# Rebalanced split-tile counts, subtract shares and hi/lo ring depth in the adjacency product of a fused graph layer with layer norm

A Trainium2 kernel in raw Bass, reviewed for correctness before it was run.

## The reference

~~~python
import numpy as np
import jax
import jax.numpy as jnp
def _softmax(x, axis=-1):
    return jax.nn.softmax(x, axis=axis)
def _gelu(x):
    return jax.nn.gelu(x, approximate=True)
def _silu(x):
    return jax.nn.silu(x)
def _sigmoid(x):
    return jax.nn.sigmoid(x)
def _layernorm(x, axis=-1, eps=1e-05):
    m = jnp.mean(x, axis=axis, keepdims=True)
    v = jnp.var(x, axis=axis, keepdims=True)
    return (x - m) / jnp.sqrt(v + eps)
def _scatter_add(tgt, idx, src, axis=0):
    return tgt.at[idx].add(src)
def _segment_sum(src, seg, n):
    return jax.ops.segment_sum(src, seg, n)
kernel_name = 'mk_adj_resnorm_d1_adj_r2_32e0d1'
def setup_inputs(seed: int=0):
    np.random.seed(seed)
    _w = jnp.asarray
    def _rec_inputs():
        import jax
        import jax.numpy as jnp
        _gk = jax.random.key(seed)
        x = -8.776e-05 + 1 * jax.random.normal(jax.random.fold_in(_gk, 1), (8192, 128), jnp.float32)
        _a = jax.random.bernoulli(jax.random.fold_in(_gk, 2), 0.000244141, (8192, 8192))
        _a = jnp.logical_or(_a, jnp.eye(8192, dtype=bool))
        _af = _a.astype(jnp.float32)
        _af = _af * jax.random.uniform(jax.random.fold_in(_gk, 3), (8192, 8192), jnp.float32, 0.05, 1)
        adj = _af
        return (x, adj)
    x, adj = _rec_inputs()
    def _L0_gnn_setup():
        import jax, jax.numpy as jnp
        import numpy as np
        N = 10000
        D = 128
        F = 128
        K = F // 8
        key = jax.random.key(seed)
        k1, k2, k3, k4, k5 = jax.random.split(key, 5)
        h = jax.random.normal(k1, (N, D), dtype=jnp.float32)
        adj = jax.random.uniform(k2, (N, N), dtype=jnp.float32)
        W1 = jax.random.normal(k3, (D, K), dtype=jnp.float32) * 0.05
        W2 = jax.random.normal(k4, (K, D, F), dtype=jnp.float32) * 0.05
        b = jax.random.normal(k5, (K, F), dtype=jnp.float32) * 0.05
        return {'h': h, 'adj': adj, 'W1': W1, 'W2': W2, 'b': b}
    _L0_gnn_all = _L0_gnn_setup()
    _L0_gnn_in = {k: v for k, v in _L0_gnn_all.items() if k in ('W1', 'W2', 'b')}
    del _L0_gnn_all
    return {'x': x, 'adj': adj, 'L0_gnn_W1': _L0_gnn_in['W1'], 'L0_gnn_W2': _L0_gnn_in['W2'], 'L0_gnn_b': _L0_gnn_in['b']}
def reference(x, adj, L0_gnn_W1, L0_gnn_W2, L0_gnn_b):
    import jax
    import jax.numpy as jnp
    def _L0_gnn_ref(h, adj, W1, W2, b):
        import jax, jax.numpy as jnp
        import numpy as np
        N = 10000
        D = 128
        F = 128
        K = F // 8
        node = h @ W1
        hw = jnp.einsum('nc,kcf->nkf', h, W2)
        x = jnp.einsum('nk,nkf->nf', node, hw)
        x = adj @ x
        x = x + node @ b
        return jax.nn.relu(x)
    x = _layernorm(x + _L0_gnn_ref(x, adj, L0_gnn_W1, L0_gnn_W2, L0_gnn_b), axis=-1)
    return x
_drawn_inputs = setup_inputs
def setup_inputs(seed=0):
    import zlib
    import numpy as np
    out = dict(_drawn_inputs(seed))
    spreads = {}
    factors = {}
    for name, (base, spread) in spreads.items():
        noise = np.random.default_rng([zlib.crc32(name.encode()), seed]).standard_normal(out[name].shape)
        drawn = base * np.exp(spread * noise) if base else spread * noise
        out[name] = jnp.asarray(drawn.astype(out[name].dtype))
    for name, factor in factors.items():
        out[name] = (out[name] * factor).astype(out[name].dtype)
    return out
~~~

## The kernel before

This version passed the check below.

~~~python
from contextlib import ExitStack
import concourse.bass as bass
from concourse import mybir
F32 = mybir.dt.float32
F32R = mybir.dt.float32r
ALU = mybir.AluOpType
ACT = mybir.ActivationFunctionType
P = 128
SQ = 32
NG = P // SQ
ROWS = 512
RG = ROWS // SQ
QT = ROWS // P
COLS = 1024
GC = COLS // NG
TC = COLS // P
HT = TC // 2
SPLITS = (5, 6, 5, 6, 5, 6, 5, 6)
LO_POOL = (4, 5, 4, 4, 4, 5, 4, 4)
SPLIT = max(SPLITS)
WHOLE = min(SPLITS)
ARING = 4
TRING = 2
SRING = 8
EPS = 1e-05
def graph_norm_kernel(nc, x, adj, W1, W2, b, out):
    N, D = x.shape
    K, _, F = W2.shape
    CH = N // COLS
    NB = N // ROWS
    KB = 512 // F
    KG = K // KB
    ORDER = (0, 2, 1, 3)
    KA = K // 2
    KV = K - KA
    HIS = 1 + (SPLIT > WHOLE)
    LOS = 1 + HIS
    SUMS = 2
    FOLDS = 2
    assert D == P and F == P and N % COLS == 0 and NB % 2 == 0
    LO_DVE = tuple(n - m for n, m in zip(SPLITS, LO_POOL))
    assert KG == len(ORDER) and KA == 8 and len(SPLITS) == CH == len(LO_POOL)
    assert (2 * sum(SPLITS)) % SRING == 0 and CH % ARING == 0 and CH % TRING == 0
    def count(per_chunk, blk, c):
        if c < 0:
            blk, c = blk - 1, c + CH
        return sum(per_chunk) * blk + sum(per_chunk[:c])
    def place(par, c, t):
        return (sum(SPLITS) * par + sum(SPLITS[:c]) + t) % SRING
    adj_v = adj.rearrange("(n r i) (c g j) -> n c g i r j", r=RG, i=SQ, c=CH, g=NG)
    x_cols = x.rearrange("(c g t i) d -> c g i t d", g=NG, t=TC, i=SQ)
    x_rows = x.rearrange("(n q p) d -> n p q d", q=QT, p=P)
    out_rows = out.rearrange("(n q p) d -> n p q d", q=QT, p=P)
    node_dram = nc.dram_tensor("node_transposed", [K, N], F32).ap()
    node_store_v = node_dram.rearrange("k (c g h i) -> c h k g i", g=NG, h=2, i=HT * SQ)
    node_load_v = node_dram.rearrange("k (n i) -> n k i", i=ROWS)
    with ExitStack() as ctx:
        def sem(name):
            return ctx.enter_context(nc.semaphore(name))
        def sb(name, shape, dtype=F32, scope=ctx):
            return scope.enter_context(nc.sbuf_tensor(name, shape, dtype))
        a_ring = sb("a_ring", [P, ARING, RG, GC])
        mix_hi = sb("mix_hi", [P, CH, SPLIT, F], F32R)
        mix_lo = sb("mix_lo", [P, CH, SPLIT, F], F32R)
        mix_f32 = sb("mix_f32", [P, CH, TC - WHOLE, F])
        b_sb = sb("b_sb", [K, F])
        ones = sb("ones", [P, P])
        ident = sb("ident", [P, P])
        eps_sb = sb("eps_sb", [P, 1])
        nodeT = sb("nodeT", [K, 2, NG, HT * SQ])
        node_blk = sb("node_blk", [K, ROWS])
        x_blk = sb("x_blk", [P, QT, D])
        relu_sb = sb("relu_sb", [P, ROWS])
        y_sb = sb("y_sb", [P, QT, F])
        o_sb = sb("o_sb", [P, QT, F])
        stats = sb("stats", [P, QT, 6])
        mv = sb("mv", [P, QT, 2])
        std = sb("std", [P, QT])
        rstd = sb("rstd", [P, QT])
        with ExitStack() as early:
            w2_hi = sb("w2_hi", [P, K, F], F32R, early)
            w2_lo = sb("w2_lo", [P, K, F], F32R, early)
            w1_sb = sb("w1_sb", [P, K], scope=early)
            xc = sb("xc", [P, 2, HT, D], scope=early)
            xT = sb("xT", [P, 2, HT, P], scope=early)
            xT_hi = sb("xT_hi", [P, 2, HT, P], F32R, early)
            xT_lo = sb("xT_lo", [P, 2, HT, P], F32R, early)
            node = sb("node", [P, 2, HT, K], scope=early)
            scaled = sb("scaled", [P, 2, KA, F], scope=early)
            w2_sb = scaled[:].rearrange("p s k f -> p (s k) f")
            folded_sum = sb("folded_sum", [P, 2, 2, F], scope=early)
            part = sb("part", [P, 2, 2, F], scope=early)
            mix_raw = sb("mix_raw", [P, WHOLE, F], scope=early)
        hi_ring = sb("hi_ring", [P, SRING, ROWS], F32R)
        lo_ring = sb("lo_ring", [P, SRING, ROWS], F32R)
        t_ring = [sb(f"t_ring{s}", [P, TC, ROWS]) for s in reversed(range(TRING))][::-1]
        bank = [ctx.enter_context(nc.psum_tensor(f"bank{i}", [P, 512], F32)) for i in range(7)]
        acc = bank[0:2]
        prod = bank[0:4]
        turned_x = bank[4]
        node_ps = bank[5]
        nodeT_ps = bank[6]
        turned_o = bank[6]
        w1_in = sem("w1_in")
        w2_in = sem("w2_in")
        ones_set = sem("ones_set")
        ident_set = sem("ident_set")
        w2_hi_done = sem("w2_hi_done")
        w2_lo_done = sem("w2_lo_done")
        x_in = [sem(f"x_in{h}") for h in range(2)]
        x_turned = sem("x_turned")
        xT_copied = sem("xT_copied")
        xT_hi_done = sem("xT_hi_done")
        xT_lo_done = sem("xT_lo_done")
        node_done = sem("node_done")
        nodeT_copied = sem("nodeT_copied")
        node_copied = sem("node_copied")
        node_stored = [sem(f"node_stored{h}") for h in range(2)]
        prod_done = sem("prod_done")
        scaled_done = sem("scaled_done")
        folded = sem("folded")
        added = sem("added")
        summed = sem("summed")
        mix_lo_done = sem("mix_lo_done")
        mix_hi_done = sem("mix_hi_done")
        a_in = [sem(f"a_in{s}") for s in range(ARING)]
        transposed = sem("transposed")
        hi_done = sem("hi_done")
        lo_pool = sem("lo_pool")
        lo_dve = sem("lo_dve")
        native_used = sem("native_used")
        split_used = sem("split_used")
        node_in = sem("node_in")
        xb_in = sem("xb_in")
        acc_done = sem("acc_done")
        relu_done = sem("relu_done")
        o_turned = sem("o_turned")
        y_done = sem("y_done")
        stats_done = sem("stats_done")
        mv_done = sem("mv_done")
        std_done = sem("std_done")
        rstd_done = sem("rstd_done")
        normed = sem("normed")
        out_stored = sem("out_stored")
        UPC = 2
        def load_adj(eng, blk, c, groups):
            s = c % ARING
            for g in groups:
                eng.dma_start(a_ring[SQ * g:SQ * (g + 1), s], adj_v[blk, c, g]).then_inc(a_in[s], 16)
        def load_x_chunk(eng, c):
            for h in range(2):
                for g in range(NG):
                    eng.dma_start(xc[SQ * g:SQ * (g + 1), h],
                                  x_cols[c, g, :, HT * h:HT * (h + 1), :]).then_inc(x_in[h], 16)
        def next_chunk(blk, c):
            return (blk, c + ARING) if c + ARING < CH else (blk + 1, c + ARING - CH)
        TILES = TC * CH
        block = ctx.enter_context(nc.Block())
        @block.sync
        def _(sp):
            load_x_chunk(sp, 0)
            sp.dma_start(w1_sb[:], W1).then_inc(w1_in, 16)
            sp.dma_start(w2_sb, W2.rearrange("k c f -> c k f")).then_inc(w2_in, 16)
            sp.dma_start(b_sb[:], b).then_inc(w2_in, 16)
            def store_node(c, h):
                sp.wait_ge(nodeT_copied, 2 * c + h + 1)
                sp.dma_start(node_store_v[c, h], nodeT[:, h]).then_inc(node_stored[h], 16)
            def turn_over(c):
                sp.wait_ge(x_turned, 2 * c)
                load_x_chunk(sp, c)
                for h in range(2):
                    store_node(c - 1, h)
            turn_over(1)
            for c in range(ARING):
                load_adj(sp, 0, c, (0, 1))
            with sp.Fori(2, CH) as c:
                turn_over(c)
            for h in range(2):
                store_node(CH - 1, h)
            for h in range(2):
                sp.wait_ge(node_stored[h], 16 * CH)
            def store_out(blk):
                sp.wait_ge(normed, blk + 1)
                sp.dma_start(out_rows[blk], o_sb[:]).then_inc(out_stored, 16)
            def step(blk, par, first, last):
                for c in range(CH):
                    if not (last and c + ARING >= CH):
                        sp.wait_ge(transposed, UPC * (CH * blk + c + 1))
                        load_adj(sp, *next_chunk(blk, c), (0, 1))
                    if c == 4:
                        sp.wait_ge(acc_done, blk)
                        sp.dma_start(node_blk[:], node_load_v[blk]).then_inc(node_in, 16)
                    if c == 6:
                        sp.wait_ge(y_done, blk)
                        sp.dma_start(x_blk[:], x_rows[blk]).then_inc(xb_in, 16)
                    if c == CH - 1 and not (first and par == 0):
                        store_out(blk - 1)
            for par in range(2):
                step(par, par, True, False)
            with sp.Fori(1, NB // 2 - 1) as pair:
                for par in range(2):
                    step(2 * pair + par, par, False, False)
            for par in range(2):
                step(NB - 2 + par, par, False, par == 1)
            store_out(NB - 1)
            sp.wait_ge(out_stored, 16 * NB)
        @block.gpsimd
        def _(pool):
            nc.gpsimd.memset(eps_sb[:], EPS)
            nc.gpsimd.memset(ones[:], 1.0).then_inc(ones_set, 1)
            pool.wait_ge(ones_set, 1)
            nc.gpsimd.affine_select(out=ident[:], in_=ones[:], compare_op=ALU.is_equal, fill=0.0, base=0,
                                    pattern=[[-1, P]], channel_multiplier=1).then_inc(ident_set, 1)
            def lo_of_x(c, h, first):
                u = 2 * c + h
                pool.wait_ge(xT_hi_done, u + 1)
                if not first:
                    pool.wait_ge(prod_done, KG * HT * (u - 1))
                nc.gpsimd.tensor_tensor(xT_lo[:, h], xT[:, h], xT_hi[:, h], ALU.subtract).then_inc(xT_lo_done, 1)
            def fold(c, t, first):
                tile = TC * c + t
                par = t % 2
                sc = scaled[:, par]
                pool.wait_ge(scaled_done, KA * (tile + 1))
                nc.gpsimd.tensor_tensor(sc[:, 0:4], sc[:, 0:4], sc[:, 4:8], ALU.add).then_inc(folded, 1)
                pool.wait_ge(folded, FOLDS * tile + 1)
                if not (first and t < 2):
                    pool.wait_ge(summed, SUMS * (tile - 1))
                nc.gpsimd.tensor_tensor(folded_sum[:, par], sc[:, 0:2], sc[:, 2:4], ALU.add).then_inc(folded, 1)
            def lo_of_mix(c, t0, t1):
                pool.wait_ge(mix_hi_done, HIS * c + 1)
                nc.gpsimd.tensor_tensor(mix_lo[:, c, t0:t1], mix_raw[:, t0:t1], mix_hi[:, c, t0:t1],
                                        ALU.subtract).then_inc(mix_lo_done, 1)
            def lo_of_whole(c):
                pool.wait_ge(mix_hi_done, HIS * (c + 1))
                nc.gpsimd.tensor_tensor(mix_lo[:, c, WHOLE:SPLIT], mix_f32[:, c, 0:SPLIT - WHOLE],
                                        mix_hi[:, c, WHOLE:SPLIT], ALU.subtract).then_inc(mix_lo_done, 1)
            def fold_chunk(c, first, last):
                for t in range(TC):
                    if t % HT == 1 and not (last and t > HT):
                        h = 1 - t // HT
                        lo_of_x(c + t // HT, h, first and h == 1)
                    fold(c, t, first)
                    if t == TC - 2:
                        lo_of_mix(c, 0, 2)
                lo_of_mix(c, 2, WHOLE)
                if SPLIT > WHOLE:
                    lo_of_whole(c)
            lo_of_x(0, 0, True)
            fold_chunk(0, True, False)
            with pool.Fori(1, CH - 1) as c:
                fold_chunk(c, False, False)
            fold_chunk(CH - 1, False, True)
            pool.wait_ge(summed, SUMS * TILES)
            pool.wait_ge(mix_lo_done, LOS * CH)
            def step(blk, par, first):
                for c in range(CH):
                    for t in range(LO_POOL[c]):
                        i = count(SPLITS, blk, c) + t
                        s = place(par, c, t)
                        pool.wait_ge(hi_done, i + 1)
                        if not (first and i < SRING):
                            pool.wait_ge(split_used, i - SRING + 1)
                        nc.gpsimd.tensor_tensor(lo_ring[:, s], t_ring[c % TRING][:, t], hi_ring[:, s],
                                                ALU.subtract).then_inc(lo_pool, 1)
            for par in range(2):
                step(par, par, True)
            with pool.Fori(1, NB // 2) as pair:
                for par in range(2):
                    step(2 * pair + par, par, False)
        @block.scalar
        def _(act):
            def copy_x(c, h, first):
                u = 2 * c + h
                act.wait_ge(x_turned, u + 1)
                if not first:
                    act.wait_ge(prod_done, KG * HT * (u - 1))
                    act.wait_ge(xT_lo_done, u - 1)
                nc.scalar.copy(xT[:, h].rearrange("p t n -> p (t n)"), turned_x[:]).then_inc(xT_copied, 1)
            def hi_of_x(c, h):
                act.wait_ge(xT_copied, 2 * c + h + 1)
                nc.scalar.copy(xT_hi[:, h], xT[:, h]).then_inc(xT_hi_done, 1)
            def copy_node(c, h, first):
                u = 2 * c + h
                act.wait_ge(node_done, u + 1)
                if not first:
                    act.wait_ge(scaled_done, KA * HT * (u - 1))
                    act.wait_ge(added, KV * HT * (u - 1))
                nc.scalar.copy(node[:, h].rearrange("p t k -> p (t k)"),
                               node_ps[:, 0:HT * K]).then_inc(node_copied, 1)
            def copy_nodeT(c, h, first):
                act.wait_ge(node_done, 2 * c + h + 1)
                if not first:
                    act.wait_ge(node_stored[h], 16 * c)
                nc.scalar.copy(nodeT[:, h].rearrange("k g (t i) -> k t g i", t=HT),
                               nodeT_ps[0:K, :].rearrange("k (t g i) -> k t g i", t=HT, g=NG)
                               ).then_inc(nodeT_copied, 1)
            def hi_of_mix(c):
                act.wait_ge(summed, SUMS * (TC * c + WHOLE))
                nc.scalar.copy(mix_hi[:, c, 0:WHOLE], mix_raw[:]).then_inc(mix_hi_done, 1)
            def hi_of_whole(c):
                act.wait_ge(summed, SUMS * (TC * c + SPLIT))
                nc.scalar.copy(mix_hi[:, c, WHOLE:SPLIT], mix_f32[:, c, 0:SPLIT - WHOLE]).then_inc(mix_hi_done, 1)
            def scale_bank(c, t, q, first):
                tile = TC * c + t
                h, par = t // HT, t % 2
                if t % HT == 0:
                    act.wait_ge(node_copied, 2 * c + h + 1)
                if first and t == 0:
                    act.wait_ge(w2_lo_done, KG)
                if not (first and t < 2):
                    act.wait_ge(folded, FOLDS * (tile - 1))
                act.wait_ge(prod_done, KG * tile + ORDER.index(q) + 1)
                for k in range(KB * q, KB * (q + 1)):
                    nc.scalar.activation(scaled[:, par, k], prod[q][:, F * (k % KB):F * (k % KB + 1)],
                                         ACT.Copy, scale=node[:, h, t % HT, k:k + 1]).then_inc(scaled_done, 1)
            def scale_chunk(c, first, last):
                for t in range(TC):
                    scale_bank(c, t, 0, first)
                    h = 1 - t // HT
                    nxt = (c + t // HT, h)
                    more = not (last and h == 0)
                    other = first and h == 1
                    if more and t % HT == 1:
                        hi_of_x(*nxt)
                    if more and t % HT == 2:
                        copy_node(*nxt, other)
                    if more and t % HT == 3:
                        copy_nodeT(*nxt, other)
                    scale_bank(c, t, 1, first)
                    if more and t % HT == 0:
                        copy_x(*nxt, other)
                    if t == WHOLE + 1:
                        hi_of_mix(c)
                    if SPLIT > WHOLE and t == TC - 1:
                        hi_of_whole(c)
            copy_x(0, 0, True)
            hi_of_x(0, 0)
            act.wait_ge(w2_in, 32)
            for q in ORDER:
                nc.scalar.copy(w2_hi[:, KB * q:KB * (q + 1)], w2_sb[:, KB * q:KB * (q + 1)]).then_inc(w2_hi_done, 1)
            copy_node(0, 0, True)
            copy_nodeT(0, 0, True)
            scale_chunk(0, True, False)
            for c in range(ARING):
                load_adj(act, 0, c, (2, 3))
            with act.Fori(1, CH - 1) as c:
                scale_chunk(c, False, False)
            scale_chunk(CH - 1, False, True)
            act.wait_ge(summed, SUMS * TILES)
            act.wait_ge(mix_lo_done, LOS * CH)
            def relu(blk, par):
                act.wait_ge(acc_done, blk + 1)
                act.wait_ge(o_turned, blk)
                nc.scalar.activation(relu_sb[:], acc[par][:], ACT.Relu).then_inc(relu_done, 1)
            def deviation(blk):
                act.wait_ge(mv_done, QT * (blk + 1))
                act.wait_ge(rstd_done, blk)
                nc.scalar.activation(std[:], mv[:, :, 1], ACT.Sqrt, bias=eps_sb[:]).then_inc(std_done, 1)
            def step(blk, par, first, last):
                for c in range(CH):
                    u = CH * blk + c
                    act.wait_ge(transposed, UPC * (u + 1))
                    if not (last and c + ARING >= CH):
                        load_adj(act, *next_chunk(blk, c), (2, 3))
                    for t in range(SPLITS[c]):
                        i = count(SPLITS, blk, c) + t
                        s = place(par, c, t)
                        if not (first and i < SRING):
                            act.wait_ge(split_used, i - SRING + 1)
                        nc.scalar.copy(hi_ring[:, s], t_ring[c % TRING][:, t]).then_inc(hi_done, 1)
                    if c == 1 and not (first and par == 0):
                        relu(blk - 1, 1 - par)
                    if c == 4 and not (first and par == 0):
                        deviation(blk - 1)
            for par in range(2):
                step(par, par, True, False)
            with act.Fori(1, NB // 2 - 1) as pair:
                for par in range(2):
                    step(2 * pair + par, par, False, False)
            for par in range(2):
                step(NB - 2 + par, par, False, par == 1)
            relu(NB - 1, 1)
            deviation(NB - 1)
        @block.vector
        def _(dve):
            def transpose(blk, c, h, first):
                if not (first and c < TRING):
                    if h == 1:
                        dve.wait_ge(hi_done, count(SPLITS, blk, c - TRING + 1))
                        dve.wait_ge(lo_pool, count(LO_POOL, blk, c - TRING + 1))
                        dve.wait_ge(lo_dve, count(LO_DVE, blk, c - TRING + 1))
                    else:
                        dve.wait_ge(native_used, CH * blk + c - TRING + 1)
                tiles = slice(SPLITS[c], TC) if h == 0 else slice(0, SPLITS[c])
                src = a_ring[:, c % ARING].rearrange("p r (t i) -> p t r i", i=SQ)[:, tiles]
                nc.vector.transpose(t_ring[c % TRING][:, tiles].rearrange("p t (r i) -> p t r i", i=SQ), src
                                    ).then_inc(transposed, 1)
            def combine(c, t, first):
                tile = TC * c + t
                h, par = t // HT, t % 2
                if not (first and t < 2):
                    dve.wait_ge(summed, SUMS * (tile - 1))
                for n in range(KV):
                    k = KA + n
                    if k % KB == 0:
                        dve.wait_ge(prod_done, KG * tile + ORDER.index(k // KB) + 1)
                    if not (first and t == 0 and n < 2):
                        dve.wait_ge(added, KV * tile + n - 1)
                    src = prod[k // KB][:, F * (k % KB):F * (k % KB + 1)]
                    factor = node[:, h, t % HT, k:k + 1]
                    dst = part[:, par, n % 2]
                    if n < 2:
                        ins = nc.vector.tensor_scalar(dst, src, factor, None, ALU.mult)
                    else:
                        ins = nc.vector.scalar_tensor_tensor(out=dst, in0=src, scalar=factor, in1=dst,
                                                             op0=ALU.mult, op1=ALU.add)
                    ins.then_inc(added, 1)
                    if not (first and t == 0):
                        last_c, last_t = (c, t - 1) if t else (c - 1, TC - 1)
                        if n == KB - 1:
                            join(last_c, last_t)
                        if n == KB + 1:
                            complete(last_c, last_t)
            def join(c, t):
                tile = TC * c + t
                dve.wait_ge(added, KV * (tile + 1))
                dve.wait_ge(folded, FOLDS * (tile + 1))
                nc.vector.tensor_tensor(part[:, t % 2], part[:, t % 2], folded_sum[:, t % 2],
                                        ALU.add).then_inc(summed, 1)
            def complete(c, t):
                dve.wait_ge(summed, SUMS * (TC * c + t) + 1)
                dst = mix_raw[:, t] if t < WHOLE else mix_f32[:, c, t - WHOLE]
                nc.vector.tensor_tensor(dst, part[:, t % 2, 0], part[:, t % 2, 1], ALU.add).then_inc(summed, 1)
            def combine_chunk(c, first, last):
                for t in range(TC):
                    if t % HT == 0:
                        dve.wait_ge(node_copied, 2 * c + t // HT + 1)
                    if t == 1 and not first:
                        dve.wait_ge(mix_lo_done, LOS * c)
                    combine(c, t, first)
                    if last and t in (2, 5):
                        if t == 2:
                            dve.wait_ge(a_in[0], 16 * NG)
                        transpose(0, 0, t // 3, True)
            for n, q in enumerate(ORDER):
                dve.wait_ge(w2_hi_done, n + 1)
                w = slice(KB * q, KB * (q + 1))
                nc.vector.tensor_tensor(w2_lo[:, w], w2_sb[:, w], w2_hi[:, w], ALU.subtract).then_inc(w2_lo_done, 1)
            combine_chunk(0, True, False)
            with dve.Fori(1, CH - 1) as c:
                combine_chunk(c, False, False)
            combine_chunk(CH - 1, False, True)
            join(CH - 1, TC - 1)
            complete(CH - 1, TC - 1)
            dve.wait_ge(summed, SUMS * TILES)
            dve.wait_ge(mix_lo_done, LOS * CH)
            def lo_parts(blk, par, c, first):
                for t in range(LO_POOL[c], SPLITS[c]):
                    i = count(SPLITS, blk, c) + t
                    s = place(par, c, t)
                    dve.wait_ge(hi_done, i + 1)
                    if not (first and i < SRING):
                        dve.wait_ge(split_used, i - SRING + 1)
                    nc.vector.tensor_tensor(lo_ring[:, s], t_ring[c % TRING][:, t], hi_ring[:, s],
                                            ALU.subtract).then_inc(lo_dve, 1)
            def finish(pair, par, stage):
                blk = 2 * pair + par
                if stage == 0:
                    dve.wait_ge(o_turned, blk + 1)
                    dve.wait_ge(xb_in, 16 * (blk + 1))
                    nc.vector.tensor_tensor(y_sb[:].rearrange("p q f -> p (q f)"), turned_o[:],
                                            x_blk[:].rearrange("p q f -> p (q f)"), ALU.add
                                            ).then_inc(y_done, 1)
                if stage == 1:
                    dve.wait_ge(y_done, blk + 1)
                    for q in range(QT):
                        nc.vector.bn_stats(stats[:, q], y_sb[:, q]).then_inc(stats_done, 1)
                if stage == 2:
                    for q in range(QT):
                        nc.vector.bn_aggr(mv[:, q], stats[:, q]).then_inc(mv_done, 1)
                if stage == 3:
                    dve.wait_ge(std_done, blk + 1)
                    nc.vector.reciprocal(rstd[:], std[:]).then_inc(rstd_done, 1)
                if stage == 4:
                    dve.wait_ge(rstd_done, blk + 1)
                    dve.wait_ge(out_stored, 16 * blk)
                    for q in range(QT):
                        ins = nc.vector.tensor_scalar(o_sb[:, q], y_sb[:, q], mv[:, q, 0:1],
                                                      rstd[:, q:q + 1], ALU.subtract, ALU.mult)
                    ins.then_inc(normed, 1)
            def before_variances(blk):
                dve.wait_ge(stats_done, QT * (blk + 1))
                dve.wait_ge(std_done, blk)
            STAGE_AT = {8: 0, 9: 1, 10: 2, 12: 3, 14: 4}
            def step(pair, par, first):
                blk = 2 * pair + par
                for c in range(CH):
                    early = first and c == 0
                    dve.wait_ge(a_in[c % ARING], 16 * NG * (CH // ARING * blk + c // ARING + 1))
                    for h in range(2):
                        stage = STAGE_AT.get(UPC * c + h)
                        if stage == 2 and not first:
                            before_variances(blk - 1)
                        if not early:
                            transpose(blk, c, h, first)
                        if stage is not None and not first:
                            finish(pair - 1 + par, 1 - par, stage)
                    if c:
                        lo_parts(blk, par, c - 1, first)
                    elif not first:
                        lo_parts(blk - 1, 1 - par, CH - 1, False)
            for par in range(2):
                step(0, par, par == 0)
            with dve.Fori(1, NB // 2) as pair:
                for par in range(2):
                    step(pair, par, False)
            lo_parts(NB - 1, 1, CH - 1, False)
            for stage in range(5):
                if stage == 2:
                    before_variances(NB - 1)
                finish(NB // 2 - 1, 1, stage)
        @block.tensor
        def _(pe):
            def turn_x(c, h):
                u = 2 * c + h
                pe.wait_ge(x_in[h], 16 * NG * (c + 1))
                pe.wait_ge(xT_copied, u)
                for t in range(HT):
                    ins = nc.tensor.transpose(turned_x[:, P * t:P * (t + 1)], xc[:, h, t], ident[:])
                ins.then_inc(x_turned, 1)
            def make_node(c, h):
                u = 2 * c + h
                pe.wait_ge(xT_copied, u + 1)
                pe.wait_ge(node_copied, u)
                pe.wait_ge(nodeT_copied, u)
                nc.tensor.matmul(nodeT_ps[0:K, :], w1_sb[:], xT[:, h].rearrange("p t n -> p (t n)"),
                                 start=True, stop=True)
                for t in range(HT):
                    ins = nc.tensor.matmul(node_ps[:, K * t:K * (t + 1)], xT[:, h, t], w1_sb[:],
                                           start=True, stop=True)
                ins.then_inc(node_done, 1)
            def products(c, t, first):
                h = t // HT
                if t % HT == 0:
                    pe.wait_ge(xT_hi_done, 2 * c + h + 1)
                    pe.wait_ge(xT_lo_done, 2 * c + h + 1)
                hi, lo = xT_hi[:, h, t % HT], xT_lo[:, h, t % HT]
                for n, q in enumerate(ORDER):
                    if first and t == 0:
                        pe.wait_ge(w2_lo_done, n + 1)
                    elif q < KG // 2:
                        pe.wait_ge(scaled_done, KA * (TC * c + t - 1) + KB * (q + 1))
                    else:
                        pe.wait_ge(added, KV * (TC * c + t - 1) + KB * (q - KG // 2 + 1))
                    w = slice(KB * q, KB * (q + 1))
                    w_hi = w2_hi[:, w].rearrange("p k f -> p (k f)")
                    w_lo = w2_lo[:, w].rearrange("p k f -> p (k f)")
                    nc.tensor.matmul(prod[q][:], lo, w_hi, start=True, stop=False)
                    nc.tensor.matmul(prod[q][:], hi, w_lo, start=False, stop=False)
                    nc.tensor.matmul(prod[q][:], hi, w_hi, start=False, stop=True).then_inc(prod_done, 1)
            def mix_chunk(c, first, last):
                for t in range(TC):
                    products(c, t, first)
                    h = 1 - t // HT
                    if not (last and h == 0):
                        if t % HT == 0:
                            turn_x(c + t // HT, h)
                        if t % HT == 1:
                            make_node(c + t // HT, h)
            pe.wait_ge(ident_set, 1)
            turn_x(0, 0)
            pe.wait_ge(w1_in, 16)
            make_node(0, 0)
            mix_chunk(0, True, False)
            with pe.Fori(1, CH - 1) as c:
                mix_chunk(c, False, False)
            mix_chunk(CH - 1, False, True)
            pe.wait_ge(summed, SUMS * TILES)
            pe.wait_ge(mix_lo_done, LOS * CH)
            def turn_result(blk):
                pe.wait_ge(relu_done, blk + 1)
                pe.wait_ge(y_done, blk)
                for q in range(QT):
                    ins = nc.tensor.transpose(turned_o[:, P * q:P * (q + 1)], relu_sb[:, P * q:P * (q + 1)],
                                              ident[:])
                ins.then_inc(o_turned, 1)
            def step(pair, par, first):
                blk = 2 * pair + par
                if not first:
                    pe.wait_ge(relu_done, blk - 1)
                sums = acc[par][:]
                for c in range(CH):
                    u = CH * blk + c
                    pe.wait_ge(transposed, UPC * u + 1)
                    for t in range(SPLITS[c], TC):
                        ins = nc.tensor.matmul(sums, mix_f32[:, c, t - WHOLE], t_ring[c % TRING][:, t],
                                               start=(c == 0 and t == SPLITS[c]), stop=False)
                    ins.then_inc(native_used, 1)
                    for t in range(SPLITS[c]):
                        s = place(par, c, t)
                        pe.wait_ge(hi_done, count(SPLITS, blk, c) + t + 1)
                        if t < LO_POOL[c]:
                            pe.wait_ge(lo_pool, count(LO_POOL, blk, c) + t + 1)
                        else:
                            pe.wait_ge(lo_dve, count(LO_DVE, blk, c) + t - LO_POOL[c] + 1)
                        nc.tensor.matmul(sums, mix_lo[:, c, t], hi_ring[:, s], start=False, stop=False)
                        nc.tensor.matmul(sums, mix_hi[:, c, t], lo_ring[:, s], start=False, stop=False)
                        nc.tensor.matmul(sums, mix_hi[:, c, t], hi_ring[:, s], start=False, stop=False
                                         ).then_inc(split_used, 1)
                    if c == 1 and not (first and par == 0):
                        turn_result(blk - 1)
                pe.wait_ge(node_in, 16 * (blk + 1))
                nc.tensor.matmul(sums, b_sb[:], node_blk[:], start=False, stop=True
                                 ).then_inc(acc_done, 1)
            for par in range(2):
                step(0, par, True)
            with pe.Fori(1, NB // 2) as pair:
                for par in range(2):
                    step(pair, par, False)
            turn_result(NB - 1)
def kernel(x, adj, L0_gnn_W1, L0_gnn_W2, L0_gnn_b):
    import numpy as np
    import concourse.bacc as bacc
    from concourse.bass_utils import run_bass_kernel_spmd
    nc = bacc.Bacc("TRN2", target_bir_lowering=False, num_devices=1)
    arrays = {"x": x, "adj": adj, "W1": L0_gnn_W1, "W2": L0_gnn_W2, "b": L0_gnn_b}
    arrays = {name: np.ascontiguousarray(a) for name, a in arrays.items()}
    ins = [nc.dram_tensor(name, a.shape, mybir.dt.from_np(a.dtype), kind="ExternalInput").ap()
           for name, a in arrays.items()]
    out = nc.dram_tensor("out", x.shape, F32, kind="ExternalOutput").ap()
    graph_norm_kernel(nc, *ins, out)
    return run_bass_kernel_spmd(nc, [arrays], core_ids=[0]).results[0]["out"]
~~~

## The change

The kernel multiplies a large adjacency matrix by mixed node features. Some 128-column tiles go through the TensorEngine natively in fp32, and the rest as hi/lo float32r pairs. The change lowers the split tiles per block from 44 to 42 and gives GpSimd an even four subtractions per chunk, with VectorE taking the remaining one or two. The hi/lo rings shrink from eight to seven slots so that two blocks (84 tiles) still map onto the ring without remainder, which also frees SBUF.

~~~diff
--- before.py
+++ after.py
@@ -14,15 +14,15 @@
 COLS = 1024
 GC = COLS // NG
 TC = COLS // P
 HT = TC // 2
-SPLITS = (5, 6, 5, 6, 5, 6, 5, 6)
-LO_POOL = (4, 5, 4, 4, 4, 5, 4, 4)
+SPLITS = (5,5,5,6,5,5,5,6)
+LO_POOL = (4,4,4,4,4,4,4,4)
 SPLIT = max(SPLITS)
 WHOLE = min(SPLITS)
 ARING = 4
 TRING = 2
-SRING = 8
+SRING = 7
 EPS = 1e-05
 def graph_norm_kernel(nc, x, adj, W1, W2, b, out):
     N, D = x.shape
     K, _, F = W2.shape
~~~

## The check

The check is the build for the chip, then a run in the instruction-level simulator with its race detector on. The run must end, and the outputs must be finite and agree with the reference within bounds. The ways it can end:

A. it passes
B. a data race: two accesses to the same memory (SBUF, PSUM or DRAM) that nothing orders, a PSUM bank conflict among them
C. a semaphore race: a wait that different increments can meet, or an increment or clear that is not ordered with a wait and can change what the wait sees
D. deadlock or hang: instructions wait on each other for ever, whether the build finds the cycle, the simulator stops, or the run times out
E. NaN or inf turns up in an output or on the way
F. wrong values: finite, but they differ from the reference by more than the check allows
G. a read of memory that was never written or still holds another tile's data, or an access out of bounds
H. the build refuses the kernel: no space, an operand or instruction that the hardware rules do not allow, or a check of the builder such as low-precision accumulation
I. the chip stops the program with an error

## The review, before the run

**Asserts and slot arithmetic.** `sum(SPLITS)` is 42 and `(2 * 42) % 7 == 0`. Both parities start at slot 0, so `place` equals the item index modulo 7. `SPLIT` and `WHOLE` stay 6 and 5, so the shapes of `mix_hi`, `mix_lo`, `mix_f32` and `mix_raw`, and `HIS` and `LOS`, are unchanged. Safe.

**Semaphore totals.** Per block, `hi_done` and `split_used` rise by 42, `lo_pool` by 32 and `lo_dve` by 10, with `LO_DVE` = (1,1,1,2,1,1,1,2). All waits go through `count`. Safe.

**Ring reuse and deadlock.** Item i waits for `split_used >= i - 6`. The tightest case is t=5 of a six-tile chunk, which needs item 3 of the previous five-tile chunk. After a six-tile chunk, t=4 also needs item 3. Both are GpSimd items, and VectorE's share of the chunk before that has already been issued. `transpose(..., h=1)` waits only on chunk c-2, whose `lo_parts` ran after the transpose of c-1. No cycle found.

**Numerics.** Fewer split tiles means more native fp32 tiles. Safe.

**SBUF overlay: least trust.** The `early` scope closes before `hi_ring`, `lo_ring` and `t_ring` are allocated, so those reuse its bytes. Most late buffers are first written after the `summed` and `mix_lo_done` waits that end the mix phase. One is not: `combine_chunk(CH - 1, False, True)` runs `transpose(0, 0, t // 3, True)` at t=2 and t=5, writing `t_ring[0]` while the mix phase is live. With `first and c < TRING` that transpose has no wait of its own. It is safe only if `t_ring[0]` lies past the early scope, which is why the list is allocated in `reversed` order.

Early bytes per partition, as offsets from the shared base:
- `w2_hi` and `w2_lo` take 16384, and `w1_sb` ends at 16448.
- `xc`, `xT`, `xT_hi` and `xT_lo` end at 32832, and `node` at 33344.
- `scaled` ends at 41536 and `folded_sum` at 43584.
- `part` is 43584–45632 and `mix_raw` is 45632–48192.

With `SRING = 8`, the two rings take 32768 and `t_ring1` ends at 49152. `t_ring0` then starts 960 bytes past the early end.

With `SRING = 7`, the rings take 28672, so `t_ring1` is 28672–45056 and `t_ring0` starts at 45056. Its first 3136 bytes cover all of `mix_raw` and the last 576 bytes of `part`: the tail of `part[:, 1, 0]` and all of `part[:, 1, 1]`.

The h=0 transpose writes tiles 5–7, from 55296 up, and is clear. The h=1 transpose after t=5 writes tiles 0–4, 45056–55296, and hits both buffers:
- `hi_of_mix(7)` on ScalarE reads `mix_raw` after `summed >= SUMS * (TC * c + WHOLE)`, which `complete(7, 4)` meets before the transpose in VectorE order. Nothing makes the transpose wait for `mix_hi_done`.
- `lo_of_mix(7, ...)` on GpSimd reads the same bytes. Nothing makes the transpose wait for `mix_lo_done` either.
- `part[:, 1]` holds the t=5 sums that `join(7, 5)` has yet to read. That join waits on `added` and `folded`, not on `transposed`. The Trainium skill's page "VectorE: DVE Perf Modes" says program order alone does not make a same-engine read after write safe.
- `combine(7, 7)` then writes `part[:, 1]` over the start of transposed tile 0.

The ScalarE and GpSimd reads against the VectorE write are unordered cross-engine accesses, so the race detector should stop the run. Without it, chunk 7's mix and block 0's tile 0 would be wrong. An allocator growing downward would mirror the layout and still overlap, because the distances from the base are the same.

**Capacity.** The peak falls from about 208.5 kB to 204.5 kB per partition, so it fits.

Chances: A 4%, B 81%, C 1%, D 3%, E 2%, F 6%, G 2%, H 1%, I 0%.

Forecast: B.

## The result

The version failed with a data race.

~~~text
RaceCondition: Single-core race (core 0)
WRITE(t_ring0) without proper synchronization with prior op WRITE(part) which is DVE instruction #622, but this WRITE is only synchronized with DVE instructions through #620.
Prior Instruction I-3815 : DVE TensorScalarPtr wait:S[added]>=493 out=[dt.float32@part_set+256:[[512, 128], [1, 128]]] in=[dt.float32@bank3_set+256:[[512, 128], [1, 128]], dt.float32@node_set+94:[[128, 128], [1, 1]], dt.float32@part_set+256:[[512, 128], [1, 128]]] op0=AluOpType.mult reverse0=False op1=AluOpType.add reverse1=False apply_transpose=False is_tensor_scalar_addr=False is_scalar_tensor_tensor=True is_tensor_tensor_scan=False negate_second_output=False  update:S[added]++1
Current Instruction I-3818 : DVE StreamTranspose out=[dt.float32@t_ring0_set:[[4096, 128], [1, 2560]]] in=[dt.float32@a_ring_set:[[16384, 128], [32, 5], [256, 16], [1, 32]]]  update:S[transposed]++1
~~~

## The repair

A later version passed the same check. Against the failing version:

~~~diff
--- before.py
+++ after.py
@@ -91,8 +91,8 @@
             folded_sum = sb("folded_sum", [P, 2, 2, F], scope=early)
             part = sb("part", [P, 2, 2, F], scope=early)
             mix_raw = sb("mix_raw", [P, WHOLE, F], scope=early)
-        hi_ring = sb("hi_ring", [P, SRING, ROWS], F32R)
-        lo_ring = sb("lo_ring", [P, SRING, ROWS], F32R)
+        hi_ring = sb("hi_ring", [P, SRING + 1, ROWS], F32R)
+        lo_ring = sb("lo_ring", [P, SRING + 1, ROWS], F32R)
         t_ring = [sb(f"t_ring{s}", [P, TC, ROWS]) for s in reversed(range(TRING))][::-1]
         bank = [ctx.enter_context(nc.psum_tensor(f"bank{i}", [P, 512], F32)) for i in range(7)]
         acc = bank[0:2]
@@ -392,6 +392,8 @@
                         dve.wait_ge(lo_dve, count(LO_DVE, blk, c - TRING + 1))
                     else:
                         dve.wait_ge(native_used, CH * blk + c - TRING + 1)
+                        if SPLITS[c] < SPLITS[c - TRING]:
+                            dve.wait_ge(lo_dve, count(LO_DVE, blk, c - TRING + 1))
                 tiles = slice(SPLITS[c], TC) if h == 0 else slice(0, SPLITS[c])
                 src = a_ring[:, c % ARING].rearrange("p r (t i) -> p t r i", i=SQ)[:, tiles]
                 nc.vector.transpose(t_ring[c % TRING][:, tiles].rearrange("p t (r i) -> p t r i", i=SQ), src
~~~

## Which parts matter

Each of these was run through the same check:

- only the part of the repair at lines 94 to 95 (from `hi_ring = sb("hi_ring", [P, SRING, ROWS], F32R)`) of the failing version: failed with a data race ("RaceCondition: Single-core race (core 0) / WRITE(t_ring1) without proper synchronization with prior op READ(t_ring1) which is DVE instruction #659, but this WRITE is only synchronized with DVE instructions through #655. / Prior Instruction I-3912 : DVE TensorTensor wait:S[split_used]>=14 out=[dt.float32r@lo_ring_set+3072:[[4096, 128], [1, 512]]] in=[dt.float32@t_ring1_set+2560:[[4096, 128], [1, 512]], dt.float32r@hi_ring_set+3072:[[4096, 128], [1, 512]]] op=AluOpType.subtract  update:S[lo_dve]++1")
- only the part of the repair at lines 395 to 395 (from `tiles = slice(SPLITS[c], TC) if h == 0 else slice(0, SPLITS[c])`) of the failing version: failed with a data race, as before

## Why

**The fault.** The buffers of the `early` scope share bytes with `hi_ring`, `lo_ring` and `t_ring`, which are allocated after the scope closes. One late buffer is written while the early ones are still live. `combine_chunk(CH - 1, False, True)` calls `transpose(0, 0, t // 3, True)` at t=2 and t=5, and `if not (first and c < TRING):` skips every wait inside `transpose` for both calls. This is safe only while the written part of `t_ring[0]` misses every early buffer that is still in use.

With offsets from the shared base, in bytes per partition, `part` spans 43584–45632 and `mix_raw` spans 45632–48192. With `SRING = 8` the rings take 32768, and `t_ring0` starts at 49152, past everything early. With `SRING = 7` they take 28672, and `t_ring0` starts at 45056. That is 64 bytes before the end of `part[:, 1, 0]`.

**The message.**
- The prior instruction waits for `added>=493`. The code's threshold is `KV * tile + n - 1` with KV = 8. Its operands are `bank3_set+256` (k = 14, so n = 6) and `node_set+94` (64 + 16 + 14, so h = 1, t % HT = 1, k = 14). This gives tile 61, which is chunk 7, t = 5, and the write goes to `part[:, 1, 0]`.
- The current instruction writes 2560 elements from the start of `t_ring0`. That is five tiles, the h=1 transpose after t=5.
- Between them only n = 7 is issued, and it waits for `added` 494, the increment of n = 5. In code order n = 5, `complete(7, 4)` and n = 6 follow each other. This fits "DVE instruction #622" being synchronized only through #620.

The order is wrong, not merely unproved. `join(7, 5)` runs later, inside `combine(7, 6)`, and still needs `part[:, 1]`. The same transpose covers `mix_raw`, which ScalarE and GpSimd may still be reading. No added semaphore alone could put `join(7, 5)` before this transpose.

**The repair, rings.** `SRING + 1` rows put `t_ring0` back at 49152. `place` still counts modulo 7, so the eighth row is only padding. This cures the overlap. It is not enough alone: that part by itself failed with another race.

**The second race.** The prior instruction there reads `t_ring1_set+2560`, which is tile 5, and waits for `split_used>=14`, so i = 20. `count(SPLITS, 0, 3)` is 15, so this is chunk 3, t = 5, in block 0. Its slot is 20 mod 7 = 6, matching `lo_ring_set+3072`.

The writer is not printed. By the code, the next write of `t_ring1` is chunk 5's h=0 transpose of tiles 5–7, whose only wait on the slot's earlier readers is on `native_used`. Tile 5 was a split tile in chunk 3 and its `lo` part is VectorE's. The last `lo_dve` wait, in chunk 4's h=1 transpose, asks for 3 and covers chunks 0–2.

In the earlier table `SPLITS[c]` equalled `SPLITS[c - TRING]`, so h=0 never touched a former split tile. The new table steps from 6 to 5 at chunks 3→5, and at 7→1 of the next block.

The added `if SPLITS[c] < SPLITS[c - TRING]:` wait orders that read before the write. The subtracts it waits for are issued earlier on VectorE, so it cannot deadlock. It also cures rather than silences. Alone it failed with a data race "as before". Both parts are needed.

**Not settled.** No output values are shown, and the message of the wait-only run is not printed. No printed message reports the `mix_raw` conflicts.

## On a chip

The overlap would do real harm by the code alone: the transpose overwrites the last 576 bytes of `part` before `join(7, 5)` reads them, and `combine(7, 7)` later writes `part[:, 1]` over transposed tile 0, so wrong values result even in strict program order. For the second race, a VectorE write after a VectorE read of the same tile, nothing shown settles whether the chip would go wrong.

## The review in hindsight

The forecast and its cause were right. The deciding step was adding up the early buffers and both ring sizes: "With `SRING = 7`, the rings take 28672, so `t_ring1` is 28672–45056 and `t_ring0` starts at 45056." That arithmetic named the tail of `part[:, 1, 0]`, which lies in the region the tool's prior instruction writes, and the h=1 transpose after t=5.

There are two flaws. The review expected the ScalarE and GpSimd reads to stop the run. The detector reported VectorE against VectorE, the transpose against the still unawaited n = 6 write of `part`.

It also missed the second race. "`transpose(..., h=1)` waits only on chunk c-2, whose `lo_parts` ran after the transpose of c-1. No cycle found." looked at the `t_ring` waits for deadlock only. It did not ask whether the h=0 wait on `native_used` still covers the tiles that transpose overwrites. Comparing `SPLITS[c]` with `SPLITS[c - 2]` shows 6 then 5 at chunks 3 and 5, so h=0 now rewrites tile 5, whose last reader signals `lo_dve`.

## What to carry to other kernels

When a buffer that shares an overlay changes size, recompute the start of every buffer behind it, and compare the bytes each write to such a buffer covers with whatever is still live at that write. When a table decides which part of a reused slot belongs to which reader, compare each entry with the one that last used the slot: a wait written for one class of reader can stop covering the slot where the boundary moves. A change of constants can break both at once, and mending one can merely uncover the other, as the run of the ring part alone did.
